# Second layer norm's statistics moved into the last pair sums, with one-hot work and final scaling re-split across Pool, ACT and DVE

A Trainium2 kernel in raw Bass, reviewed for correctness before it was run.

## The reference

~~~python
import numpy as np
import jax
import jax.numpy as jnp
def _softmax(x, axis=-1):
    return jax.nn.softmax(x, axis=axis)
def _gelu(x):
    return jax.nn.gelu(x, approximate=True)
def _silu(x):
    return jax.nn.silu(x)
def _sigmoid(x):
    return jax.nn.sigmoid(x)
def _layernorm(x, axis=-1, eps=1e-05):
    m = jnp.mean(x, axis=axis, keepdims=True)
    v = jnp.var(x, axis=axis, keepdims=True)
    return (x - m) / jnp.sqrt(v + eps)
def _scatter_add(tgt, idx, src, axis=0):
    return tgt.at[idx].add(src)
def _segment_sum(src, seg, n):
    return jax.ops.segment_sum(src, seg, n)
kernel_name = 'mk_gnn_resnorm_d2_gnn_r8_28f723'
def setup_inputs(seed: int=0):
    np.random.seed(seed)
    _w = jnp.asarray
    def _rec_inputs():
        import jax
        import jax.numpy as jnp
        _gk = jax.random.key(seed)
        x = -0.000202 + 1 * jax.random.normal(jax.random.fold_in(_gk, 1), (6250, 128), jnp.float32)
        src = jax.random.randint(jax.random.fold_in(_gk, 2), (100000,), 0, 6250, jnp.int32)
        dst = jnp.minimum((6250 * jax.random.uniform(jax.random.fold_in(_gk, 3), (100000,)) ** 2.0).astype(jnp.int32), 49999)
        _o = jnp.argsort(dst, stable=True)
        src = src[_o]
        dst = dst[_o]
        edge_weight = jax.random.uniform(jax.random.fold_in(_gk, 12), (100000,), jnp.float32, 0.0, 0.999999)
        return (x, src, dst, edge_weight)
    x, src, dst, edge_weight = _rec_inputs()
    def _L0_gnn_setup():
        import jax, jax.numpy as jnp
        import numpy as np
        N_NODES = 6250
        N_EDGES = 100000
        D_IN = 128
        U = 128
        H = 128
        key = jax.random.key(seed)
        ks = jax.random.split(key, 8)
        s = lambda d: 1.0 / np.sqrt(d)
        x = jax.random.normal(ks[0], (N_NODES, D_IN), dtype=jnp.float32)
        edge_index = jax.random.randint(ks[1], (2, N_EDGES), 0, N_NODES, dtype=jnp.int64)
        W1 = jax.random.normal(ks[2], (D_IN, U), dtype=jnp.float32) * s(D_IN)
        b1 = jax.random.normal(ks[3], (U,), dtype=jnp.float32) * 0.01
        W2 = jax.random.normal(ks[4], (2 * U, H), dtype=jnp.float32) * s(2 * U)
        b2 = jax.random.normal(ks[5], (H,), dtype=jnp.float32) * 0.01
        W3 = jax.random.normal(ks[6], (H, H), dtype=jnp.float32) * s(H)
        b3 = jax.random.normal(ks[7], (H,), dtype=jnp.float32) * 0.01
        return {'x': x, 'edge_index': edge_index, 'W1': W1, 'b1': b1, 'W2': W2, 'b2': b2, 'W3': W3, 'b3': b3}
    _L0_gnn_all = _L0_gnn_setup()
    _L0_gnn_in = {k: v for k, v in _L0_gnn_all.items() if k in ('W1', 'b1', 'W2', 'b2', 'W3', 'b3')}
    del _L0_gnn_all
    def _L1_gnn_setup():
        import jax, jax.numpy as jnp
        import numpy as np
        N_NODES = 12500
        N_EDGES = 200000
        D_IN = 128
        D_OUT = 128
        key = jax.random.key(seed)
        k1, k2, k3, k4 = jax.random.split(key, 4)
        X = jax.random.normal(k1, (N_NODES, D_IN), dtype=jnp.float32)
        edge_index = jax.random.randint(k2, (2, N_EDGES), 0, N_NODES, dtype=jnp.int32)
        edge_values = jax.random.uniform(k3, (N_EDGES,), dtype=jnp.float32)
        W = jax.random.normal(k4, (D_OUT, D_IN), dtype=jnp.float32) * 0.01
        b = jnp.zeros((D_OUT,), dtype=jnp.float32)
        return {'X': X, 'edge_index': edge_index, 'edge_values': edge_values, 'W': W, 'b': b}
    _L1_gnn_all = _L1_gnn_setup()
    _L1_gnn_in = {k: v for k, v in _L1_gnn_all.items() if k in ('W', 'b')}
    del _L1_gnn_all
    return {'x': x, 'src': src, 'dst': dst, 'edge_weight': edge_weight, 'L0_gnn_W1': _L0_gnn_in['W1'], 'L0_gnn_b1': _L0_gnn_in['b1'], 'L0_gnn_W2': _L0_gnn_in['W2'], 'L0_gnn_b2': _L0_gnn_in['b2'], 'L0_gnn_W3': _L0_gnn_in['W3'], 'L0_gnn_b3': _L0_gnn_in['b3'], 'L1_gnn_W': _L1_gnn_in['W'], 'L1_gnn_b': _L1_gnn_in['b']}
def reference(x, src, dst, edge_weight, L0_gnn_W1, L0_gnn_b1, L0_gnn_W2, L0_gnn_b2, L0_gnn_W3, L0_gnn_b3, L1_gnn_W, L1_gnn_b):
    import jax
    import jax.numpy as jnp
    def _L0_gnn_ref(x, edge_index, W1, b1, W2, b2, W3, b3):
        import jax, jax.numpy as jnp
        import numpy as np
        N_NODES = 6250
        N_EDGES = 100000
        D_IN = 128
        U = 128
        H = 128
        h = x @ W1 + b1
        src = edge_index[0]
        dst = edge_index[1]
        h_i = h[dst]
        h_j = h[src]
        e = jnp.concatenate([h_i, h_j - h_i], axis=-1)
        m = jax.nn.relu(e @ W2 + b2)
        m = jax.nn.relu(m @ W3 + b3)
        out = jax.ops.segment_max(m, dst, num_segments=N_NODES)
        return jax.nn.relu(out)
    def _L1_gnn_ref(X, edge_index, edge_values, W, b):
        import jax, jax.numpy as jnp
        import numpy as np
        N_NODES = 12500
        N_EDGES = 200000
        D_IN = 128
        D_OUT = 128
        dst = edge_index[0]
        src = edge_index[1]
        msgs = edge_values[:, None] * X[src]
        AX = jax.ops.segment_sum(msgs, dst, num_segments=X.shape[0])
        return jnp.einsum('nd,od->no', AX, W) + b
    edge_index = jnp.stack([src, dst])
    x = _layernorm(x + _L0_gnn_ref(x, edge_index, L0_gnn_W1, L0_gnn_b1, L0_gnn_W2, L0_gnn_b2, L0_gnn_W3, L0_gnn_b3), axis=-1)
    x = _layernorm(x + _L1_gnn_ref(x, edge_index, edge_weight, L1_gnn_W, L1_gnn_b), axis=-1)
    return x
_drawn_inputs = setup_inputs
def setup_inputs(seed=0):
    import zlib
    import numpy as np
    out = dict(_drawn_inputs(seed))
    spreads = {'L1_gnn_b': (0.0, 0.1)}
    factors = {'L0_gnn_b1': 8.0, 'L0_gnn_b2': 8.0, 'L0_gnn_b3': 5.819}
    for name, (base, spread) in spreads.items():
        noise = np.random.default_rng([zlib.crc32(name.encode()), seed]).standard_normal(out[name].shape)
        drawn = base * np.exp(spread * noise) if base else spread * noise
        out[name] = jnp.asarray(drawn.astype(out[name].dtype))
    for name, factor in factors.items():
        out[name] = (out[name] * factor).astype(out[name].dtype)
    return out
~~~

## The kernel before

This version passed the check below.

Parts that the change does not touch are left out, as marked.

~~~python
import concourse.bass as bass
from concourse import mybir
from contextlib import ExitStack
P = 128
D = 128
N = 6250
E = 100000
H = -(-N // P)
NP = P * H
HX = -(-H // 4) * 4
GT = 4
GE = GT * P
TA = 2 * GT
PA = 98
T = PA * TA
EP = T * P
G = T // GT
UN = 4
IT = G // UN
RING = 3 * UN
RB = 6
AHEAD = 4
LATE = 2
EARLY = 3
AT = 4
ATS = RING // AT
HOT_DVE = 16
FARS = 3
HOT_ACT = 49 - HOT_DVE
TF = -(-E // P)
BEAT = 5
PACE = 7
STOCK = 7
ITR = G // RING
EPA = TA * P
LASTN = N - (H - 1) * P
LASTE = E - (PA - 1) * EPA
CH = 7
CN = CH * P
NORM = [8, 8, 8, 8, 8, 6, 3]
NC = len(NORM)
XL = 16
NBK = H
SL = 3
CK = 2
FR = P
K = T // CK
GK = GT // CK
SLOTS = SL * FR
KW = D + 1
RW = 400
RD = SL * KW + 1
NF = K
NX = NBK + 1
USED = (CK * P + (SL - 1) * NBK) // SL
NPAIR = (K * USED + NBK * (P - 1)) // P
PU = 20
PL = 10
PS = 5
AHEAD = 4
RR = 3 * UN
RS = RR // GK
SLOT_STEPS = 3
SB = 4
ST = SB * GT
NV = 6
PERM_LAG = 6
PERM_STEPS = 4
RELS = 8192
ROUND = 12582912.0
THIRD = 1.0 / 3.0
NB = -(-H // GT)
LO = 64
DEFER = 5
PASSED = (T - 2 * ST) * NV // 2 // D
WIDE = LO + NX
SPLIT = 4
EPS = 1e-5
WEIGHTS, CONSTS = 6, 14
assert sum(NORM) == H and SPLIT * CH % GT == 0 and H == CH * CH and G % UN == 0 and USED < FR and NF <= NPAIR and NPAIR + NX <= 4 * P and RR % (2 * GK) == 0 and G % SB == 0 and RING % SB == 0 and N < RELS and 0 < LASTE <= EPA and 0 < LASTN <= P
ALU = mybir.AluOpType
ACT = mybir.ActivationFunctionType
AX_X = mybir.AxisListType.X
# ... lines 84 to 86 left out
BF = mybir.dt.bfloat16
def gnn_kernel(nc, x, src, dst, edge_weight, W1, b1, W2, b2, W3, b3, WL, bL, out):
    ds = bass.ds
    IOA = bass.IndirectOffsetOnAxis
    with ExitStack() as ctx:
        def sb(name, shape, dt=F32):
            return ctx.enter_context(nc.sbuf_tensor(name, shape, dt))
        def psum(name, shape):
            return ctx.enter_context(nc.psum_tensor(name, shape, F32))
        def sem(name):
            return ctx.enter_context(nc.semaphore(name))
        def dram(name, shape, dt=F32):
            return nc.dram_tensor(name, shape, dt, kind="Internal").ap()
# ... lines 100 to 172 left out
        x1 = q_sb
        compact_T = [a.rearrange("p h d -> p (h d)") for a in (q_sb, x_sb)]
        tile_of = sb("tile_of", [P, H])
        tile_i = sb("tile_i", [P, H], I32)
        tile_less = sb("tile_less", [P, 2, CH, TA])
        tile_in = sb("tile_in", [P, H])
        below = sb("below", [P, H])
        start = sb("start", [P, H + 1])
        full = sb("full", [P, H])
        in_col = sb("in_col", [P, H])
        col_full = sb("col_full", [P, H])
        col_off = sb("col_off", [P, H])
        col_off_i = sb("col_off_i", [P, HX], I32)
        end_i = sb("end_i", [P, H], I32)
        part = sb("part", [P, 2, max(NORM), 6])
        mv = sb("mv", [P, H, 2])
        std = sb("std", [P, H])
        rstd = sb("rstd", [P, H])
        shift_by = sb("shift_by", [P, H])
        eps = sb("eps", [P, 1])
        row_bc = sb("row_bc", [P, RB, 2 * GE], U8)
        win = sb("win", [P, UN, GT, D])
        oh = sb("oh", [P, 2, GE])
        junk = sb("junk", [P, GT, P])
        blk_oh = sb("blk_oh", [P, 2, GT, NBK], BF)
        third = sb("third", [P, GK * NBK])
        rows3 = sb("rows3", [P, GK, NBK + 1])
        first_b = sb("first_b", [P, 2, GK, NBK + 1], BF)
        _, picked = (scratch[:, k * GT * NBK:(k + 1) * GT * NBK].rearrange("p (t b) -> p t b", b=NBK) for k in range(2))
        many = whole[0:NX, 4 * HX * D:4 * HX * D + K]
        firsts, step_hi = (whole[0:WIDE, 4 * HX * D + k * K:4 * HX * D + (k + 1) * K] for k in (1, 2))
# ... lines 204 to 260 left out
        COUNT, MANY = GT * NBK, GT * NBK + GK * NBK
# ... lines 262 to 266 left out
        VALS = MANY + GK
        VG = GK * SL * NV
# ... lines 269 to 322 left out
        def runs(i, r, n=UN):
            return not isinstance(i, int) or 0 <= n * i + r < G
        def old(i, r, n=UN):
            return not isinstance(i, int) or n * i + r >= 0
        def turn_of(i, r):
            return RING // SB * i + r // SB
        ROWS0 = [len(range(r, G, RB)) for r in range(RB)]
        WINS0 = [len(range(r, G, UN)) for r in range(UN)]
        PAIRS0 = [16 * (ROWS0[r] + (IT if r < UN else 0)) for r in range(RB)] + [16 * (GT * WINS0[r] + GK * IT) for r in range(UN)]
        def on_act(r):
            return r % 4 != 3
        def by_act(i, r):
            return sum(map(on_act, range(PU))) * i + sum(map(on_act, range(r)))
        by_pool = lambda cols: range((cols.start + cols.stop + 1) // 2, cols.stop)
        by_scalar = lambda cols: range(cols.start, by_pool(cols).start)
        def batch(b):
            return range(b * GT, min(H, (b + 1) * GT))
        tiles = tab.rearrange("(f p) w -> f p w", p=P)
        node = lambda a: a.rearrange("(h p) d -> p h d", p=P)
        block = ctx.enter_context(nc.Block())
        @block.gpsimd
        def _(pool):
            nc.gpsimd.memset(ident[:], 0.0).then_inc(consts_a, 1)
            nc.gpsimd.memset(shift[:], 0.0).then_inc(consts_a, 1)
            nc.gpsimd.memset(corner[:], 0.0).then_inc(consts_a, 1)
            nc.gpsimd.memset(ones[:], 1.0).then_inc(consts_a, 1)
            nc.gpsimd.memset(eps[:], EPS).then_inc(consts_a, 1)
            nc.gpsimd.memset(three_b[:], 0.0).then_inc(consts_a, 1)
            kw = dict(allow_small_or_imprecise_dtypes=True)
            nc.gpsimd.iota(chunk_at[:], pattern=[[CN, CH]], base=0, channel_multiplier=0, **kw).then_inc(consts, 1)
            nc.gpsimd.iota(iota_n[:], pattern=[[1, CN]], base=0, channel_multiplier=0, **kw).then_inc(consts, 1)
            nc.gpsimd.iota(lasts_i[:, TA:TA + 1], pattern=[[0, 1]], base=0, channel_multiplier=TA, **kw).then_inc(consts, 1)
            nc.gpsimd.iota(node_id[:], pattern=[[P, H]], base=0, channel_multiplier=1, **kw).then_inc(consts, 1)
            nc.gpsimd.iota(iota_p[:], pattern=[[0, 1]], base=0, channel_multiplier=1, **kw).then_inc(consts, 1)
            nc.gpsimd.iota(iota_f[:], pattern=[[1, P]], base=0, channel_multiplier=0, **kw).then_inc(consts, 1)
            pool.wait_ge(consts_a, 6)
            nc.gpsimd.affine_select(out=ident[:], in_=ident[:], compare_op=ALU.not_equal, fill=1.0, base=0,
                                    pattern=[[-1, P]], channel_multiplier=1).then_inc(consts, 1)
# ... lines 361 to 370 left out
            nc.gpsimd.affine_select(out=corner[:], in_=corner[:], compare_op=ALU.not_equal, fill=1.0, base=1 - P,
                                    pattern=[[1, P]], channel_multiplier=P).then_inc(consts, 1)
            pool.wait_ge(consts, CONSTS - 1)
            nc.gpsimd.affine_select(out=diff[:], in_=ident[:], compare_op=ALU.not_equal, fill=-1.0, base=-1,
                                    pattern=[[1, P]], channel_multiplier=-1).then_inc(consts, 1)
            pool.wait_ge(wt_ld, 16 * WEIGHTS)
            nc.gpsimd.tensor_tensor(wpq[:, 0, :], w2[:, 0, :], w2[:, 1, :], ALU.subtract).then_inc(wpq_done, 1)
            nc.gpsimd.tensor_copy(wpq[:, 1, :], w2[:, 1, :]).then_inc(wpq_done, 1)
            beats = {1: (wT_ps, 2), 2: (wf_ps, 1), 8: (pq_ps, 2 * (HX // GT)), 9: (start_next, 1)}
            beats.update({k: (xT_ps, 2 * k - 1) for k in range(3, 8)})
            pool.wait_ge(dst_st, 16)
            for c in range(CH):
                k = c % len(edge_rows)
                pool.wait_ge(tile_found, c + 1)
                if c >= len(edge_rows):
                    pool.wait_ge(counted, c - len(edge_rows) + 1)
                for h in range(CH):
                    if (c * CH + h) % BEAT == 0 and (c * CH + h) // BEAT in beats:
                        pool.wait_ge(*beats[(c * CH + h) // BEAT])
                    pool.indirect_dma_start(edge_rows[k][:, h, :], None, dst_tab[:, :],
                                            IOA(ap=tile_i[:, c * CH + h:c * CH + h + 1], axis=0)).then_inc(tile_rows[k], 16)
            pool.wait_ge(q_st, 16 * (HX // GT))
            pool.wait_ge(rel_ready, 1)
            pool.wait_ge(tr_copied, 1)
            for g in range(G):
                if g >= STOCK:
                    pool.wait_ge(m1_done, g - STOCK + 1)
                for j in range(min(GT, TF - GT * g)):
                    t = GT * g + j
                    if 0 < t and t % 2 == 0 and PACE * (t // 2) <= H:
                        pool.wait_ge(placed, PACE * (t // 2))
                    elif g < STOCK and t % 2 == 0 and t > 0:
                        pool.wait_ge(p_ev, t - 2 * (H // PACE))
                    pool.indirect_dma_start(qg[:, g % RING, j, :], None, q_tab[:, :], IOA(ap=src_ti[:, t:t + 1], axis=0)).then_inc(q_ld[g % RING], 16)
            for s in range(UN):
                pool.wait_ge(run_st[s], 16 * IT)
            pool.wait_ge(perm_ready, G - 3 * SB + 1)
            beats = {20: (x1_sum, 1), 24: (x1_sum, 2), 26: (rstd_done, 2), 28: (x1_sum, 3), 30: (rstd_done, 3), 36: (x1_sum, 4),
                     38: (rstd_done, 4), 44: (x1_sum, 5), 46: (rstd_done, 5)}
            for h in range(H):
                if h in beats:
                    pool.wait_ge(*beats[h])
                if h == PASSED:
                    pool.wait_ge(vals_ps, G)
                pool.indirect_dma_start(rows[:, h, :], None, seg_tab[:, :],
                                        IOA(ap=end_i[:, h:h + 1], axis=0)).then_inc(seg_ld[chunk_of[h]], 16)
            pool.wait_ge(fat_zero, 1)
            pool.wait_ge(zero_st, 16 * (NPAIR - NF + NX))
            for u in range(G // 2):
                if u + 1 < G // 2:
                    pool.wait_ge(fat_ps, 2 * GK * (u + 2))
                pool.wait_ge(at_ev, 2 * u // AT + 1)
                pool.wait_ge(keys_done, 2 * u + 2)
                for k in range(2 * GK * u, 2 * GK * (u + 1)):
                    pool.wait_ge(fat_ev, k + 1)
                    pool.indirect_dma_start(tab[:, :], IOA(ap=row_at[0:FR, k:k + 1], axis=0), fat[0:FR, k % RR, :], None).then_inc(fat_st[k // GK % RS], 16)
            for c, cols in enumerate(norm_cols):
                pool.wait_ge(rstd_done, NC + c + 1)
                for k in by_pool(cols):
                    last = nc.gpsimd.tensor_scalar(acc[:, k, :], acc[:, k, :], rstd[:, k:k + 1], shift_by[:, k:k + 1], ALU.mult, ALU.add)
                last.then_inc(out_pool, 1)
        @block.sync
        def _(sp):
            ev = lambda a: a[0:(PA - 1) * EPA].rearrange("(p j) -> p j", j=EPA)
            tail = lambda a: a[(PA - 1) * EPA:E].rearrange("(a j) -> a j", a=1)
            cut = 96
            sp.dma_start(dst_i[0:cut, :], ev(dst)[0:cut, :]).then_inc(dst_ld, 16)
            sp.wait_ge(pads_set, 2)
            sp.dma_start(prev_i[1:PA, :], ev(dst)[:, EPA - 1:EPA], allow_slow_non_contiguous=True).then_inc(dst_ld, 16)
            sp.dma_start(dst_i[cut:PA - 1, :], ev(dst)[cut:PA - 1, :]).then_inc(dst_ld, 16)
            sp.dma_start(dst_i[PA - 1:PA, 0:LASTE], tail(dst)).then_inc(dst_ld, 16)
            sp.wait_ge(tabs_ready, 1)
# ... lines 443 to 482 left out
            def p_store(b):
                sp.wait_ge(p_ev, b + 1)
                sp.dma_start(p_tab.rearrange("(h p) d -> p h d", p=P)[:, b * GT:(b + 1) * GT, :], p_sb[:, b * GT:(b + 1) * GT, :]
                             ).then_inc(x_ld[b] if b < UN else p_st, 16)
            sp.wait_ge(base_ld, 32)
            for b in range(UN):
# ... lines 489 to 530 left out
            def xw_store(b):
                sp.wait_ge((xw_even, xw_odd)[b % 2], b // 2 + 1)
                sp.dma_start(xw_tab.rearrange("(h p) d -> p h d", p=P)[:, b * GT:(b + 1) * GT, :], xw[:, b * GT:(b + 1) * GT, :]
                             ).then_inc(x_ld[b] if b < UN else xw_st, 16)
            for g in range(UN, 2 * UN):
                sp.wait_ge(pick_done, g - UN + 1)
# ... lines 537 to 551 left out
                    for g in (2 * u + UN, 2 * u + UN + 1):
                        chunks(g)
                if 0 < u and u + 3 < G // 2:
                    sp.wait_ge(pick_done, 2 * (u + 1) + 2)
                    for g in (2 * u + UN + 2, 2 * u + UN + 3):
                        rows1(g)
            for s in range(RS):
                sp.wait_ge(fat_st[s], 16 * GK * len(range(s, G, RS)))
            def pair_rows(i, r):
                if old(i, r - PL, PU):
                    sp.wait_ge(sum_ps, grp(i, r - PL, PU) + 1)
                    sp.sem_inc(sp_waited, 1)
                sp.dma_start(loaded[:, r % PL, 0:RD], tiles[ds(grp(i, r, PU), 1)].rearrange("a p w -> (a p) w")[:, 0:RD]).then_inc(pair_ld[r % PL], 16)
            for r in range(PU):
                pair_rows(0, r)
            with sp.Fori(1, NPAIR // PU) as i:
                for r in range(PU):
                    pair_rows(i, r)
            for r in range(NPAIR % PU):
                pair_rows(NPAIR // PU, r)
            for c, cols in enumerate(norm_cols):
                sp.wait_ge(out_done, c + 1)
                sp.wait_ge(out_pool, c + 1)
                end = min(cols.stop, H - 1)
                sp.dma_start(node(out[cols.start * P:end * P, :]), acc[:, cols.start:end, :]).then_inc(out_st, 16)
            sp.dma_start(out[(H - 1) * P:N, :], acc[0:LASTN, H - 1, :]).then_inc(out_st, 16)
            sp.wait_ge(out_st, 16 * (NC + 1))
        @block.scalar
        def _(act):
            for sbuf, a in ((w1[:], W1), (w2[:], W2.rearrange("(k p) d -> p k d", p=P)), (wl[:], WL)):
                act.dma_start(sbuf, a).then_inc(wt_ld, 16)
            act.dma_start(x_sb[:, 0:XL, :], node(x[0:XL * P, :])).then_inc(x_ld[0], 16)
            for k, a in enumerate((b1, b2, b3)):
                act.dma_start(bias[:, k:k + 1], a.rearrange("(p a) -> p a", a=1)).then_inc(wt_ld, 16)
            act.wait_ge(wT_ps, 2)
            nc.scalar.activation(wT[:, :, :], z_ps[:, 0, 0:2 * D].rearrange("p (k d) -> p k d", d=D), ACT.Copy).then_inc(wT_sb, 1)
            def xT_copy(k):
                act.wait_ge(xT_ps, k + 1)
# ... lines 590 to 599 left out
            nc.scalar.activation(wf[:, :, :], z_ps[:, 1, 0:2 * D].rearrange("p (k d) -> p k d", d=D), ACT.Copy).then_inc(wf_sb, 1)
            nc.scalar.activation(bias12[:], z_ps[:, 1, 2 * D:2 * D + 1], ACT.Identity, bias=bias[:, 1:2]).then_inc(wf_sb, 1)
            act.dma_start(w3[:], W3).then_inc(late_ld, 16)
            act.dma_start(bl_bc[:], bL.rearrange("(a d) -> a d", a=1).to_broadcast([P, D])).then_inc(late_ld, 16)
# ... lines 604 to 627 left out
            def relu_1(i, r):
                s = r % 2
                act.wait_ge(m1_done, grp(i, r) + 1)
                if old(i, r - 2):
                    act.wait_ge(z_done, grp(i, r - 2) + 1)
                nc.scalar.activation(m1[:, s, :], m1_ps[:, s, :], ACT.Relu, bias=bias12[:]).then_inc(relu1, 1)
            def relu_2(i, r):
                s = r % 2
                act.wait_ge(z_done, grp(i, r) + 1)
                nc.scalar.activation(z_ps[:, s, :], z_ps[:, s, :], ACT.Relu, bias=bias[:, 2:3]).then_inc(relu2, 1)
            def run_copy(i, r):
                act.wait_ge(t_done, grp(i, r) + 1)
# ... lines 640 to 658 left out
            for r in range(4):
                step0(IT, r)
            def roots(n, c):
                act.wait_ge(var_done, n * NC + c + 1)
                cols = norm_cols[c]
                nc.scalar.activation(std[:, cols], mv[:, cols, 1], ACT.Sqrt, bias=eps[:]).then_inc(std_done, 1)
            def place_far(h):
                if h >= HOT_DVE + FARS:
                    act.wait_ge(act_hot, h - FARS - HOT_DVE + 1)
                nc.scalar.activation(scratch[:, h % FARS * P:(h % FARS + 1) * P], iota_f[:], ACT.Abs, bias=in_col[:, h:h + 1], scale=-1.0).then_inc(far_done, 1)
            def place_hot(h):
                act.wait_ge(far_done, h - HOT_DVE + 1)
                nc.scalar.activation(hot[h], scratch[:, h % FARS * P:(h % FARS + 1) * P], ACT.Relu, bias=1.0, scale=-1.0).then_inc(act_hot, 1)
            act.wait_ge(m1_done, G)
            act.wait_ge(t_done, G)
# ... lines 674 to 686 left out
            for c, cols in enumerate(norm_cols[:EARLY]):
                roots(0, c)
                act.wait_ge(rstd_done, c + 1)
                for h in range(cols.start, cols.stop):
                    last = nc.scalar.activation(x1[:, h, :], x1_sums[:, h, :], ACT.Identity, bias=shift_by[:, h:h + 1], scale=rstd[:, h:h + 1])
# ... lines 692 to 706 left out
            def row_at_ev(i, r):
                act.wait_ge(at_ps, ATS * i + r // AT + 1)
                nc.scalar.activation(row_at[0:FR, ds(GK * grp(i, r, RING), AT * GK)], at_bank[r // AT], ACT.Identity, bias=iota_p[0:FR, :]).then_inc(at_ev, 1)
            def fat_copy(i, r):
                for c in range(GK):
# ... lines 712 to 729 left out
            for r in range(G - RING * ITR):
                step1(ITR, r)
            def key_far(i, r):
                act.wait_ge(pair_ld[r % PL], PAIRS0[r % PL] + 16 * (PU // PL * i + r // PL + 1))
                if old(i, r - PS, PU):
                    act.wait_ge(sum_ps, grp(i, r - PS, PU) + 1)
                key = SL * KW - 1
                nc.scalar.activation(far[:, r % PS, :], iota_f[:], ACT.Abs, bias=loaded[:, r % PL, key:key + 1], scale=-1.0).then_inc(far_done, 1)
            def key_hot(i, r):
                act.wait_ge(far_done, HOT_ACT + by_act(i, r) + 1)
                nc.scalar.activation(node_hot[:, r % PS, SL - 1, :], far[:, r % PS, :], ACT.Relu, bias=1.0, scale=-1.0).then_inc(act_hot, 1)
            def third_hots(i, n):
                for r in range(n + 1):
                    if r < n and on_act(r):
                        key_far(i, r)
                    if r > 0 and on_act(r - 1):
                        key_hot(i, r - 1)
            third_hots(0, PU)
            with act.Fori(1, NPAIR // PU) as i:
                third_hots(i, PU)
            third_hots(NPAIR // PU, NPAIR % PU)
            for c in range(NC + 1):
                if c < NC:
                    roots(1, c)
                if c >= 1:
                    act.wait_ge(rstd_done, NC + c)
                    for k in by_scalar(norm_cols[c - 1]):
                        last = nc.scalar.activation(acc[:, k, :], acc[:, k, :], ACT.Identity, bias=shift_by[:, k:k + 1], scale=rstd[:, k:k + 1])
                    last.then_inc(out_done, 1)
        @block.vector
        def _(dve):
            chain = [0]
            def link(ins):
                chain[0] += 1
                ins.then_inc(dve_own, 1)
                dve.wait_ge(dve_own, chain[0])
            V = nc.vector
            V.memset(prev_i[:], -1).then_inc(pads_set, 1)
            V.memset(dst_i[96:PA, LASTE:], N).then_inc(pads_set, 1)
            V.memset(src_i[96:PA, LASTE:], N).then_inc(pads_set, 1)
            V.memset(w_a[96:PA, LASTE:], 0.0).then_inc(pads_set, 1)
            V.memset(x_sb[:, H - 1:HX, :], 0.0).then_inc(pads_set, 1)
            V.memset(zeros[:], 0.0).then_inc(pads_set, 1)
            V.memset(col_off_i[:, H:], 0)
# ... lines 774 to 790 left out
            def node_partition(c):
# ... lines 792 to 795 left out
                V.scalar_tensor_tensor(node_oh[0:PA, s, 0:CN], iota_n[0:PA, :], last_c[:, c:c + 1], above[0:PA, s, 0:CN],
                                       ALU.is_le, ALU.mult).then_inc(node_oh_done, 1)
            def node_tile(c):
                cols = slice(c * CH, (c + 1) * CH)
# ... lines 800 to 814 left out
            link(V.tensor_scalar(opens[:], cont[:], -1.0, 1.0, ALU.mult, ALU.add))
            V.tensor_tensor_scan(cid[:], opens[:], opens[:], 0.0, ALU.add, ALU.max).then_inc(opens_done, 1)
            dve.wait_ge(src_ld, 48)
            V.tensor_copy(src_f[:], src_i[:]).then_inc(src_ready, 1)
# ... lines 819 to 842 left out
            def places(n, a, b, known):
                new = slice((0, SPLIT * CH + CH)[n], known)
                cols = slice(a, b)
                dve.wait_ge(counted, -(-known // CH))
                V.scalar_tensor_tensor(start[:, new], tile_of[:, new], float(P), below[:, new], ALU.mult, ALU.add).then_inc(start_done, 1)
                dve.wait_ge(start_next, n + 1)
                V.tensor_tensor(full[:, cols], end_ps[:, cols], start[:, cols], ALU.is_gt).then_inc(full_done, 1)
# ... lines 850 to 854 left out
                link(V.scalar_tensor_tensor(in_col[:, cols], in_col_ps[:, cols], 1.0, full[:, cols], ALU.add, ALU.mult))
                V.tensor_scalar(in_col[:, cols], in_col[:, cols], -1.0, None, ALU.add).then_inc(places_done, 1)
                dve.wait_ge(places_done, n + 1)
            def one_hots(columns):
                for h in columns:
                    V.tensor_scalar(hot[h], iota_f[:], in_col[:, h:h + 1], None, ALU.is_equal).then_inc(hot_done, 1)
            def by_tile(n, outs):
                dve.wait_ge(tr_out, n + 1)
# ... lines 863 to 877 left out
            def one_hot(i, r):
                s = r % 2
                dve.wait_ge(row_ld[r % RB], 16 * (RING // RB * i + r // RB + 1))
                if old(i, r - 2, RING):
                    dve.wait_ge(m1_done, grp(i, r - 2, RING) + 1)
                V.tensor_scalar(oh[:, s, :], row_bc[:, r % RB, 0:GE], iota_p[:], None, ALU.is_equal).then_inc(oh_done, 1)
            def block_hot(i, r):
                s = r % 2
                if old(i, r - 2, RING):
                    dve.wait_ge(slot_ps, grp(i, r - 2, RING) + 1)
                V.tensor_tensor(blk_oh[:, s, :, :], iota_f[:, 0:NBK].unsqueeze(1).to_broadcast([P, GT, NBK]),
                                blk_t[:, ds(GT * grp(i, r, RING), GT)].unsqueeze(2).to_broadcast([P, GT, NBK]), ALU.is_equal).then_inc(blk_done, 1)
            def rows_of(i, r):
                s = r % 2
                dve.wait_ge(slot_ps, grp(i, r, RING) + 1)
                V.tensor_scalar(third[:], s_ps[:, s, COUNT:COUNT + GK * NBK], THIRD, ROUND, ALU.mult, ALU.add).then_inc(slot_step, 1)
            def firsts_of(i, r):
                step = SLOT_STEPS * grp(i, r, RING)
# ... lines 896 to 901 left out
                V.tensor_tensor_scan(first_b[:, r % 2, :, :].rearrange("p c b -> p (c b)"), keep[:, :, :].rearrange("p c b -> p (c b)"),
                                     rows3[:, :, :].rearrange("p c b -> p (c b)"), 0.0, ALU.mult, ALU.add).then_inc(first_done, 1)
            def slots_of(i, r):
                s = r % 2
# ... lines 906 to 1026 left out
            for r in range(left - DEFER, left + PERM_LAG + SB + 1):
                sums_of(ITR - 1, r)
                values_of(ITR - 1, r)
            def moments(c, v):
                for h in range(NORM[c]):
                    last = V.bn_stats(part[:, c % 2, h, :], v[:, h, :])
                link(last)
                for h in range(NORM[c]):
                    last = V.bn_aggr(mv[:, norm_cols[c].start + h, :], part[:, c % 2, h, :])
                last.then_inc(var_done, 1)
            def scales(n, c):
                cols = norm_cols[c]
                dve.wait_ge(std_done, n * NC + c + 1)
                link(V.reciprocal(rstd[:, cols], std[:, cols]))
                V.scalar_tensor_tensor(shift_by[:, cols], mv[:, cols, 0], -1.0, rstd[:, cols], ALU.mult, ALU.mult).then_inc(rstd_done, 1)
            dve.wait_ge(m1_done, G)
            dve.wait_ge(t_done, G)
# ... lines 1044 to 1061 left out
            link(V.tensor_scalar(begin[:], begin_bank, float(FR), None, ALU.mult))
            V.tensor_scalar(moved[:], moved[:], begin[:, :], None, ALU.add).then_inc(moved_done, 1)
            V.tensor_tensor(turn[:], begin_bank, last_f[:], ALU.add).then_inc(turn_done, 1)
            dve.wait_ge(turn_done, 1)
            V.tensor_scalar(passed[:], iota_n[0:NX, 0:NPAIR], turn[:, :], None, ALU.is_ge).then_inc(turn_done, 1)
            dve.wait_ge(vals_in, 2 * G // SB)
            link(V.tensor_copy(comb_i[:], slot_vals[:, :, 0]))
# ... lines 1069 to 1079 left out
            V.tensor_scalar(acc_at[:], passed_bank[0:1, :], float(NBK - 1), float(P), ALU.min, ALU.mult)
            V.tensor_scalar(end_at[:], end_bank, -1.0, 0.0, ALU.add, ALU.max).then_inc(pairs_done, 1)
            for k, bank in enumerate(rel_banks):
                dve.wait_ge(rel_ps, k + 1)
                n = min(GE, -(-SL * K // P) * P - k * GE)
                V.tensor_copy(rel_rows[:, k * GE:k * GE + n], bank[:, 0:n]).then_inc(rel_rows_done, 1)
            for c, cols in enumerate(norm_cols):
                dve.wait_ge(seg_ld[c], 16 * NORM[c])
                for h in range(cols.start, cols.stop):
                    last = V.scalar_tensor_tensor(x1_sums[:, h, :], rows[:, h, :], full[:, h:h + 1], x_sb[:, h, :], ALU.mult, ALU.add)
# ... lines 1090 to 1093 left out
                if c >= EARLY:
                    dve.wait_ge(rstd_done, c + 1)
                    for h in range(cols.start, cols.stop):
                        last = V.tensor_scalar(x1[:, h, :], x1_sums[:, h, :], rstd[:, h:h + 1], shift_by[:, h:h + 1], ALU.mult, ALU.add)
# ... lines 1098 to 1126 left out
            def bias_added(c):
                cols = norm_cols[c]
                V.tensor_tensor(acc[:, cols, :], acc[:, cols, :], bl_bc[:, :].unsqueeze(1).to_broadcast([P, NORM[c], D]), ALU.add).then_inc(res_done, 1)
            dve.wait_ge(x1_done, EARLY)
            dve.wait_ge(x1_late, NC - EARLY)
            for r in range(UN):
                picks(0, r)
# ... lines 1134 to 1142 left out
            dve.wait_ge(xw_ps, HX // GT)
            V.memset(fat[:, :, SL * KW:], 0.0).then_inc(fat_zero, 1)
            for r in range(LATE):
                keys(0, r)
            for r in range(UN, RING):
                step1(0, r)
                if r < UN + UN:
                    bias_added(r - UN)
            with dve.Fori(1, ITR) as i:
                for r in range(RING):
                    step1(i, r)
            for r in range(G - RING * ITR + LATE):
                step1(ITR, r)
            for c in range(UN, NC):
                bias_added(c)
            dve.wait_ge(res_done, NC)
            def pair_hot(i, r):
                dve.wait_ge(pair_ld[r % PL], PAIRS0[r % PL] + 16 * (PU // PL * i + r // PL + 1))
                if old(i, r - PS, PU):
                    dve.wait_ge(sum_ps, grp(i, r - PS, PU) + 1)
                n = SL - on_act(r)
                V.tensor_tensor(node_hot[:, r % PS, 0:n, :], iota_f[:, :].unsqueeze(1).to_broadcast([P, n, P]),
                                loaded[:, r % PL, 0:n * KW].rearrange("p (q w) -> p q w", w=KW)[:, :, D:KW].to_broadcast([P, n, P]),
                                ALU.is_equal).then_inc(node_hot_done, 1)
            def pair_add(i, r, at):
                dve.wait_ge(sum_ps, grp(i, r, PU) + 1)
                if old(i, r - 1, PU):
                    dve.wait_ge(sum_done, grp(i, r, PU))
                V.tensor_tensor(acc_cols[:, ds(at, D)], acc_cols[:, ds(at, D)], sum_bank[r % PS], ALU.add).then_inc(sum_done, 1)
            def blocks_at(first, n):
                _, at = nc.values_load_multi_w_load_instructions(
                    acc_at[0:1, ds(first, n)], engines=bass.OrderedEngineSet([mybir.EngineType.DVE]), min_val=0, max_val=(NBK - 1) * D,
                    skip_runtime_bounds_check_because="a pair's block of nodes is one of the 49")
                return at
            def pairs(i, n, ahead):
                at = blocks_at(PU * i, n)
                for r in range(n):
                    if r + AHEAD < n + ahead:
                        pair_hot(i, r + AHEAD)
                    pair_add(i, r, at[r])
            dve.wait_ge(fat_ps, K)
            for r in range(AHEAD):
                pair_hot(0, r)
            pairs(0, PU, AHEAD)
            with dve.Fori(1, NPAIR // PU) as i:
                pairs(i, PU, AHEAD)
            pairs(NPAIR // PU, NPAIR % PU, 0)
            dve.wait_ge(sum_done, NPAIR)
            for c in range(NC + 1):
                if c < NC:
                    moments(c, acc[:, norm_cols[c], :])
                if c >= 1:
                    scales(1, c - 1)
        @block.tensor
        def _(pe):
            mm = nc.tensor.matmul
            pe.wait_ge(consts, CONSTS)
            def node_lasts(c):
                pe.wait_ge(node_oh_done, c + 1)
                if c >= 2:
                    pe.wait_ge(tile_found, c - 1)
                for h in range(CH):
                    for a in range(2):
                        last = mm(lasts_v(c)[:, h, :], lhsT=node_oh[0:PA, c % 2, h * P:(h + 1) * P], rhs=lasts_b[:, a, :], start=a == 0, stop=a == 1)
                last.then_inc(lasts_ps, 1)
            def x_transposed(k):
                if k * GT % XL == 0:
                    pe.wait_ge(x_ld[k * GT // XL], 16)
                if k >= 2:
# ... lines 1212 to 1237 left out
            mm(z_ps[:, 1, 0:2 * D], lhsT=wT[:, 0, :], rhs=wpq[:, :, :].rearrange("p k d -> p (k d)"), start=True, stop=True)
            mm(z_ps[:, 1, 2 * D:2 * D + 1], lhsT=w2[:, 0, :], rhs=bias[:, 0:1], start=True, stop=True).then_inc(wf_ps, 1)
            for k in range(2, HX // GT + 3, 2):
                for c in (k, k + 1):
# ... lines 1242 to 1267 left out
            def place(stage, b):
# ... lines 1269 to 1271 left out
                else:
                    pe.wait_ge(hot_done, H + min(HOT_DVE, batch(b)[-1] + 1))
                    if batch(b)[-1] >= HOT_DVE:
                        pe.wait_ge(act_hot, batch(b)[-1] + 1 - HOT_DVE)
# ... lines 1276 to 1444 left out
            pe.wait_ge(step_done, 1)
            pe.wait_ge(xw_even, (HX // GT + 1) // 2)
            pe.wait_ge(xw_odd, HX // GT // 2)
            for r in range(RING):
                step1(0, r)
            with pe.Fori(1, ITR) as i:
                for r in range(RING):
                    step1(i, r)
            for r in range(G - RING * ITR):
                step1(ITR, r)
            def pair_sum(i, r):
                pe.wait_ge(node_hot_done, grp(i, r, PU) + 1)
                if old(i, r - PS, PU):
                    pe.wait_ge(sum_done, grp(i, r - PS, PU) + 1)
                for q in range(SL):
                    if q == SL - 1 and on_act(r):
                        pe.wait_ge(act_hot, HOT_ACT + by_act(i, r) + 1)
                    last = mm(sum_bank[r % PS], lhsT=node_hot[:, r % PS, q, :], rhs=loaded[:, r % PL, q * KW:q * KW + D], start=q == 0, stop=q == SL - 1)
                last.then_inc(sum_ps, 1)
            pe.wait_ge(fat_ev, K)
            for r in range(PU):
                pair_sum(0, r)
            with pe.Fori(1, NPAIR // PU) as i:
                for r in range(PU):
                    pair_sum(i, r)
            for r in range(NPAIR % PU):
                pair_sum(NPAIR // PU, r)
_INS = ["x", "src", "dst", "edge_weight", "L0_gnn_W1", "L0_gnn_b1", "L0_gnn_W2", "L0_gnn_b2", "L0_gnn_W3", "L0_gnn_b3",
        "L1_gnn_W", "L1_gnn_b"]
def kernel(**inputs):
    import numpy as np
    import concourse.bacc as bacc
    from concourse.bass_utils import run_bass_kernel_spmd
    nc = bacc.Bacc("TRN2", target_bir_lowering=False, num_devices=1)
    arrays, args = {}, []
    for name in _INS:
        a = np.ascontiguousarray(inputs[name])
        arrays[f"in_{name}_dram"] = a
        args.append(nc.dram_tensor(f"in_{name}_dram", a.shape, mybir.dt.from_np(a.dtype), kind="ExternalInput").ap())
    out = nc.dram_tensor("out_dram", (N, D), F32, kind="ExternalOutput").ap()
    gnn_kernel(nc, *args, out)
    r = run_bass_kernel_spmd(nc, [arrays], core_ids=[0])
    return r.results[0]["out_dram"]
~~~

## The change

The pair loop now stops at trip `TURNS`, and the last `ENDS` pairs are unrolled so that the second layer norm of the first 16 node blocks can start inside them. A block's `bn_stats` runs at pair `FIRST_END + 2 * b`, by which time no pair can still add to that block. To make room on the Vector engine, Pool builds the slot-1 one-hot of the pair after each such block. After the sums, ACT and Pool scale the first five chunks while DVE scales the last two.

~~~diff
--- before.py
+++ after.py
@@ -21,8 +21,10 @@
 RB = 6
 AHEAD = 4
 LATE = 2
 EARLY = 3
+INSIDE = 2
+SHARED = 5
 AT = 4
 ATS = RING // AT
 HOT_DVE = 16
 FARS = 3
@@ -184,8 +186,9 @@
         col_off = sb("col_off", [P, H])
         col_off_i = sb("col_off_i", [P, HX], I32)
         end_i = sb("end_i", [P, H], I32)
         part = sb("part", [P, 2, max(NORM), 6])
+        part_in = sb("part_in", [P, INSIDE * max(NORM), 6])
         mv = sb("mv", [P, H, 2])
         std = sb("std", [P, H])
         rstd = sb("rstd", [P, H])
         shift_by = sb("shift_by", [P, H])
@@ -334,8 +337,16 @@
         def by_act(i, r):
             return sum(map(on_act, range(PU))) * i + sum(map(on_act, range(r)))
         by_pool = lambda cols: range((cols.start + cols.stop + 1) // 2, cols.stop)
         by_scalar = lambda cols: range(cols.start, by_pool(cols).start)
+        FIRST_END = (K * USED + P - 1) // P
+        TURNS = (FIRST_END - 1) // PU
+        ENDS = NPAIR - PU * TURNS
+        in_turn = {FIRST_END + 2 * b - PU * TURNS: b for b in range(INSIDE * NORM[0])}
+        def on_pool(r):
+            return r - 1 in in_turn
+        def by_pools(r):
+            return sum(map(on_pool, range(r)))
         def batch(b):
             return range(b * GT, min(H, (b + 1) * GT))
         tiles = tab.rearrange("(f p) w -> f p w", p=P)
         node = lambda a: a.rearrange("(h p) d -> p h d", p=P)
@@ -423,9 +434,15 @@
                 pool.wait_ge(keys_done, 2 * u + 2)
                 for k in range(2 * GK * u, 2 * GK * (u + 1)):
                     pool.wait_ge(fat_ev, k + 1)
                     pool.indirect_dma_start(tab[:, :], IOA(ap=row_at[0:FR, k:k + 1], axis=0), fat[0:FR, k % RR, :], None).then_inc(fat_st[k // GK % RS], 16)
-            for c, cols in enumerate(norm_cols):
+            for r in range(ENDS):
+                if on_pool(r):
+                    pool.wait_ge(pair_ld[r % PL], PAIRS0[r % PL] + 16 * (PU // PL * TURNS + r // PL + 1))
+                    pool.wait_ge(sum_ps, grp(TURNS, r - PS, PU) + 1)
+                    nc.gpsimd.tensor_scalar(node_hot[:, r % PS, 1, :], iota_f[:], loaded[:, r % PL, KW + D:KW + D + 1], None, ALU.is_equal).then_inc(out_pool, 1)
+            pool.wait_ge(sum_done, NPAIR)
+            for c, cols in enumerate(norm_cols[:SHARED]):
                 pool.wait_ge(rstd_done, NC + c + 1)
                 for k in by_pool(cols):
                     last = nc.gpsimd.tensor_scalar(acc[:, k, :], acc[:, k, :], rstd[:, k:k + 1], shift_by[:, k:k + 1], ALU.mult, ALU.add)
                 last.then_inc(out_pool, 1)
@@ -563,16 +580,19 @@
                     sp.sem_inc(sp_waited, 1)
                 sp.dma_start(loaded[:, r % PL, 0:RD], tiles[ds(grp(i, r, PU), 1)].rearrange("a p w -> (a p) w")[:, 0:RD]).then_inc(pair_ld[r % PL], 16)
             for r in range(PU):
                 pair_rows(0, r)
-            with sp.Fori(1, NPAIR // PU) as i:
+            with sp.Fori(1, TURNS) as i:
                 for r in range(PU):
                     pair_rows(i, r)
-            for r in range(NPAIR % PU):
-                pair_rows(NPAIR // PU, r)
+            for r in range(ENDS):
+                pair_rows(TURNS, r)
             for c, cols in enumerate(norm_cols):
-                sp.wait_ge(out_done, c + 1)
-                sp.wait_ge(out_pool, c + 1)
+                if c < SHARED:
+                    sp.wait_ge(out_done, c + 1)
+                    sp.wait_ge(out_pool, by_pools(ENDS) + c + 1)
+                else:
+                    sp.wait_ge(res_done, NC + c - SHARED + 1)
                 end = min(cols.stop, H - 1)
                 sp.dma_start(node(out[cols.start * P:end * P, :]), acc[:, cols.start:end, :]).then_inc(out_st, 16)
             sp.dma_start(out[(H - 1) * P:N, :], acc[0:LASTN, H - 1, :]).then_inc(out_st, 16)
             sp.wait_ge(out_st, 16 * (NC + 1))
@@ -744,19 +764,25 @@
                         key_far(i, r)
                     if r > 0 and on_act(r - 1):
                         key_hot(i, r - 1)
             third_hots(0, PU)
-            with act.Fori(1, NPAIR // PU) as i:
+            with act.Fori(1, TURNS) as i:
                 third_hots(i, PU)
-            third_hots(NPAIR // PU, NPAIR % PU)
-            for c in range(NC + 1):
-                if c < NC:
-                    roots(1, c)
-                if c >= 1:
-                    act.wait_ge(rstd_done, NC + c)
-                    for k in by_scalar(norm_cols[c - 1]):
-                        last = nc.scalar.activation(acc[:, k, :], acc[:, k, :], ACT.Identity, bias=shift_by[:, k:k + 1], scale=rstd[:, k:k + 1])
-                    last.then_inc(out_done, 1)
+            for r in range(ENDS + 1):
+                if r < ENDS and on_act(r):
+                    key_far(TURNS, r)
+                if r > 0 and on_act(r - 1):
+                    key_hot(TURNS, r - 1)
+                if r - 4 in in_turn and (in_turn[r - 4] + 1) % NORM[0] == 0:
+                    roots(1, in_turn[r - 4] // NORM[0])
+            act.wait_ge(sum_done, NPAIR)
+            for c in range(SHARED):
+                act.wait_ge(rstd_done, NC + c + 1)
+                for k in by_scalar(norm_cols[c]):
+                    last = nc.scalar.activation(acc[:, k, :], acc[:, k, :], ACT.Identity, bias=shift_by[:, k:k + 1], scale=rstd[:, k:k + 1])
+                last.then_inc(out_done, 1)
+                if c + INSIDE < NC:
+                    roots(1, c + INSIDE)
         @block.vector
         def _(dve):
             chain = [0]
             def link(ins):
@@ -1160,8 +1186,12 @@
                 dve.wait_ge(pair_ld[r % PL], PAIRS0[r % PL] + 16 * (PU // PL * i + r // PL + 1))
                 if old(i, r - PS, PU):
                     dve.wait_ge(sum_ps, grp(i, r - PS, PU) + 1)
                 n = SL - on_act(r)
+                if isinstance(i, int) and i == TURNS and on_pool(r):
+                    if n == SL:
+                        V.tensor_scalar(node_hot[:, r % PS, SL - 1, :], iota_f[:], loaded[:, r % PL, SL * KW - 1:SL * KW], None, ALU.is_equal)
+                    n = 1
                 V.tensor_tensor(node_hot[:, r % PS, 0:n, :], iota_f[:, :].unsqueeze(1).to_broadcast([P, n, P]),
                                 loaded[:, r % PL, 0:n * KW].rearrange("p (q w) -> p q w", w=KW)[:, :, D:KW].to_broadcast([P, n, P]),
                                 ALU.is_equal).then_inc(node_hot_done, 1)
             def pair_add(i, r, at):
@@ -1183,17 +1213,41 @@
             dve.wait_ge(fat_ps, K)
             for r in range(AHEAD):
                 pair_hot(0, r)
             pairs(0, PU, AHEAD)
-            with dve.Fori(1, NPAIR // PU) as i:
+            with dve.Fori(1, TURNS) as i:
                 pairs(i, PU, AHEAD)
-            pairs(NPAIR // PU, NPAIR % PU, 0)
+            stats_at = {}
+            for r in range(ENDS):
+                if r % PU == 0:
+                    at = blocks_at(PU * TURNS + r, min(PU, ENDS - r))
+                if r + AHEAD < ENDS:
+                    pair_hot(TURNS, r + AHEAD)
+                pair_add(TURNS, r, at[r % PU])
+                if r in in_turn:
+                    b = in_turn[r]
+                    chain[0] += 1
+                    stats_at[b] = chain[0]
+                    V.bn_stats(part_in[:, b, :], acc[:, b, :]).then_inc(dve_own, 1)
+                if r - 1 in in_turn:
+                    b = in_turn[r - 1]
+                    dve.wait_ge(dve_own, stats_at[b])
+                    last = V.bn_aggr(mv[:, b, :], part_in[:, b, :])
+                    if b + 1 == norm_cols[chunk_of[b]].stop:
+                        last.then_inc(var_done, 1)
+                if r - 6 in in_turn and (in_turn[r - 6] + 1) % NORM[0] == 0:
+                    scales(1, in_turn[r - 6] // NORM[0])
             dve.wait_ge(sum_done, NPAIR)
-            for c in range(NC + 1):
-                if c < NC:
-                    moments(c, acc[:, norm_cols[c], :])
-                if c >= 1:
+            for c in range(INSIDE, NC):
+                moments(c, acc[:, norm_cols[c], :])
+                if c > INSIDE:
                     scales(1, c - 1)
+            scales(1, NC - 1)
+            for c in range(SHARED, NC):
+                dve.wait_ge(rstd_done, NC + c + 1)
+                for k in range(norm_cols[c].start, norm_cols[c].stop):
+                    last = V.tensor_scalar(acc[:, k, :], acc[:, k, :], rstd[:, k:k + 1], shift_by[:, k:k + 1], ALU.mult, ALU.add)
+                last.then_inc(res_done, 1)
         @block.tensor
         def _(pe):
             mm = nc.tensor.matmul
             pe.wait_ge(consts, CONSTS)
@@ -1456,20 +1510,22 @@
                 pe.wait_ge(node_hot_done, grp(i, r, PU) + 1)
                 if old(i, r - PS, PU):
                     pe.wait_ge(sum_done, grp(i, r - PS, PU) + 1)
                 for q in range(SL):
+                    if q == 1 and isinstance(i, int) and i == TURNS and on_pool(r):
+                        pe.wait_ge(out_pool, by_pools(r) + 1)
                     if q == SL - 1 and on_act(r):
                         pe.wait_ge(act_hot, HOT_ACT + by_act(i, r) + 1)
                     last = mm(sum_bank[r % PS], lhsT=node_hot[:, r % PS, q, :], rhs=loaded[:, r % PL, q * KW:q * KW + D], start=q == 0, stop=q == SL - 1)
                 last.then_inc(sum_ps, 1)
             pe.wait_ge(fat_ev, K)
             for r in range(PU):
                 pair_sum(0, r)
-            with pe.Fori(1, NPAIR // PU) as i:
+            with pe.Fori(1, TURNS) as i:
                 for r in range(PU):
                     pair_sum(i, r)
-            for r in range(NPAIR % PU):
-                pair_sum(NPAIR // PU, r)
+            for r in range(ENDS):
+                pair_sum(TURNS, r)
 _INS = ["x", "src", "dst", "edge_weight", "L0_gnn_W1", "L0_gnn_b1", "L0_gnn_W2", "L0_gnn_b2", "L0_gnn_W3", "L0_gnn_b3",
         "L1_gnn_W", "L1_gnn_b"]
 def kernel(**inputs):
     import numpy as np
~~~

## The check

The check is the build for the chip, then a run in the instruction-level simulator with its race detector on. The run must end, and the outputs must be finite and agree with the reference within bounds. The ways it can end:

A. it passes
B. a data race: two accesses to the same memory (SBUF, PSUM or DRAM) that nothing orders, a PSUM bank conflict among them
C. a semaphore race: a wait that different increments can meet, or an increment or clear that is not ordered with a wait and can change what the wait sees
D. deadlock or hang: instructions wait on each other for ever, whether the build finds the cycle, the simulator stops, or the run times out
E. NaN or inf turns up in an output or on the way
F. wrong values: finite, but they differ from the reference by more than the check allows
G. a read of memory that was never written or still holds another tile's data, or an access out of bounds
H. the build refuses the kernel: no space, an operand or instruction that the hardware rules do not allow, or a check of the builder such as low-precision accumulation
I. the chip stops the program with an error

## The review, before the run

**Constants.** H = NBK = 49, K = 392, USED = 354 // 3 = 118 and NPAIR = 52479 // 128 = 409. FIRST_END = 46383 // 128 = 362, TURNS = 361 // 20 = 18 and ENDS = 409 - 360 = 49. `in_turn` has keys 2, 4, ..., 32 for b = 0..15, so `on_pool(r)` is true for r = 3, 5, ..., 33.

**Block finished before its statistics.** Blocks 0..b fill at most (46256 + 127(b+1)) // 128 <= 362 + b pairs. Their last pair index is therefore at most 361 + b. Before `bn_stats` at pair 362 + 2b, `pair_add` has waited `sum_done` for all earlier adds. Safe for any data.

**`dve_own`.** `stats_at[b]` is the chain count at that `bn_stats`. At r = 22 the `link` in `scales` comes one count later, and the wait at r = 23 is already met. Safe. `part_in` has 16 private slots and is written once each.

**`var_done`, `std_done`, `rstd_done`.** The aggregate of block 7 is at DVE r = 17, `roots(1, 0)` at ACT r = 20 and `scales(1, 0)` at DVE r = 22. DVE r = 17 needs ACT only up to r = 18, so there is no cycle. Chunk 1 runs at 33, 36 and 38 in the same way. After the sums, ACT issues `roots(1, c + INSIDE)` early enough for every `scales`.

**Output counts.** Pool gives 16 + 5 increments of `out_pool`, and SP waits for `by_pools(ENDS) + c + 1`. `res_done` goes from NC to NC + 2, matching the two late chunks. Safe.

**`loaded` and `pair_ld`.** 360 is a multiple of PL, PS and 4, so slots and counts continue correctly for r up to 48. SP reloads a slot only after `sum_ps`. PE gives that increment after waiting for Pool, so Pool's read is covered.

**`node_hot`, the least trusted place.** For pairs given to Pool, DVE must leave slot 1 alone. The guard is `if isinstance(i, int) and i == TURNS and on_pool(r)`. However, `pair_hot` runs AHEAD = 4 pairs early.

In `with dve.Fori(1, TURNS) as i: pairs(i, PU, AHEAD)`, the last trip is i = 17, and it calls `pair_hot(i, 4)` to `pair_hot(i, 23)`. These are pairs 344 to 363. The unrolled tail starts with `pair_hot(TURNS, r + AHEAD)` at r = 0, which is pair 364. So pairs 360..363 get their one-hots inside the loop, where `i` is a register value and the guard is false.

Pair 363 is r = 3 of the tail, and `on_pool(3)` is true. In the loop it is r = 23. Since 23 % 4 = 3, `on_act` is false and n = 3, so DVE writes `node_hot[:, 3, 0:3, :]`. Pool also writes `node_hot[:, 3, 1, :]` for r = 3.

DVE waits for `pair_ld[3]` and `sum_ps` >= 359. Pool waits for the same `pair_ld[3]` count and `grp(TURNS, -2, PU) + 1` = 359. Neither waits for `node_hot_done` or `out_pool` from the other. The two writes become ready together on two engines with nothing between them.

PE waits for both before it reads, and both write the same one-hot values, so the numbers would be right. The write-write pair is still unordered, and a race detector sees it. From r = 5 on, the tail's `pair_hot` takes the guarded path, so only this pair overlaps.

**Other `node_hot` reuse.** Pool's write at r follows PE's read at r - 5 through `sum_ps`. DVE's write at r + 5 waits for PE, which waited for `out_pool`. Safe.

**Build.** `part_in` adds 384 bytes per partition. The tail adds three static `blocks_at` loads, which leans on register allocation. Pool touches no PSUM. No refusal is evident. The formulas are unchanged.

Chances: A 8%, B 81%, C 3%, D 2%, E 0.5%, F 1%, G 1%, H 3%, I 0.5%.

Forecast: B

## The result

The version failed with a data race.

~~~text
RaceCondition: Single-core race (core 0)
WRITE(whole) without proper synchronization with prior op WRITE(whole) which is Pool instruction #1300, but this WRITE is only synchronized with Pool instructions through #27.
Prior Instruction I-4831 :  PL TensorScalarPtr wait:S[sum_ps]>=359 out=[dt.float32@whole_set+7936:[[28160, 128], [1, 128]]] in=[dt.float32@iota_f_set:[[128, 128], [1, 128]], dt.float32@whole_set+2513:[[28160, 128], [1, 1]]] op0=AluOpType.is_equal reverse0=False op1=AluOpType.bypass reverse1=False apply_transpose=False is_tensor_scalar_addr=False is_scalar_tensor_tensor=False is_tensor_tensor_scan=False negate_second_output=False  update:S[out_pool]++1
Current Instruction I-21599 : DVE TensorTensor wait:S[sum_ps]>=R[DVE_tmp_21586] out=[dt.float32@whole_set+7808:[[28160, 128], [1, 384]]] in=[dt.float32@iota_f_set:[[128, 128], [0, 3], [1, 128]], dt.float32@whole_set+2384:[[28160, 128], [129, 3], [0, 128]]] op=AluOpType.is_equal  update:S[node_hot_done]++1
  F
~~~

## The repair

A later version passed the same check. Against the failing version:

~~~diff
--- before.py
+++ after.py
@@ -16,19 +16,19 @@
 EP = T * P
 G = T // GT
 UN = 4
 IT = G // UN
 RING = 3 * UN
 RB = 6
 AHEAD = 4
 LATE = 2
 EARLY = 3
-INSIDE = 2
+INSIDE = 3
 SHARED = 5
 AT = 4
 ATS = RING // AT
 HOT_DVE = 16
 FARS = 3
 HOT_ACT = 49 - HOT_DVE
 TF = -(-E // P)
 BEAT = 5
 PACE = 7
@@ -335,21 +335,21 @@
         def on_act(r):
             return r % 4 != 3
         def by_act(i, r):
             return sum(map(on_act, range(PU))) * i + sum(map(on_act, range(r)))
         by_pool = lambda cols: range((cols.start + cols.stop + 1) // 2, cols.stop)
         by_scalar = lambda cols: range(cols.start, by_pool(cols).start)
         FIRST_END = (K * USED + P - 1) // P
         TURNS = (FIRST_END - 1) // PU
         ENDS = NPAIR - PU * TURNS
-        in_turn = {FIRST_END + 2 * b - PU * TURNS: b for b in range(INSIDE * NORM[0])}
+        in_turn = {FIRST_END + 15 * b // 8 - PU * TURNS: b for b in range(INSIDE * NORM[0])}
         def on_pool(r):
-            return r - 1 in in_turn
+            return r >= AHEAD and r - 1 in in_turn
         def by_pools(r):
             return sum(map(on_pool, range(r)))
         def batch(b):
             return range(b * GT, min(H, (b + 1) * GT))
         tiles = tab.rearrange("(f p) w -> f p w", p=P)
         node = lambda a: a.rearrange("(h p) d -> p h d", p=P)
         block = ctx.enter_context(nc.Block())
         @block.gpsimd
         def _(pool):
@@ -1228,21 +1228,22 @@
                     chain[0] += 1
                     stats_at[b] = chain[0]
                     V.bn_stats(part_in[:, b, :], acc[:, b, :]).then_inc(dve_own, 1)
                 if r - 1 in in_turn:
                     b = in_turn[r - 1]
                     dve.wait_ge(dve_own, stats_at[b])
                     last = V.bn_aggr(mv[:, b, :], part_in[:, b, :])
                     if b + 1 == norm_cols[chunk_of[b]].stop:
                         last.then_inc(var_done, 1)
-                if r - 6 in in_turn and (in_turn[r - 6] + 1) % NORM[0] == 0:
+                if r - 6 in in_turn and (in_turn[r - 6] + 1) % NORM[0] == 0 and in_turn[r - 6] + 1 < INSIDE * NORM[0]:
                     scales(1, in_turn[r - 6] // NORM[0])
             dve.wait_ge(sum_done, NPAIR)
+            scales(1, INSIDE - 1)
             for c in range(INSIDE, NC):
                 moments(c, acc[:, norm_cols[c], :])
                 if c > INSIDE:
                     scales(1, c - 1)
             scales(1, NC - 1)
             for c in range(SHARED, NC):
                 dve.wait_ge(rstd_done, NC + c + 1)
                 for k in range(norm_cols[c].start, norm_cols[c].stop):
                     last = V.tensor_scalar(acc[:, k, :], acc[:, k, :], rstd[:, k:k + 1], shift_by[:, k:k + 1], ALU.mult, ALU.add)
~~~

## Which parts matter

Each of these was run through the same check:

- only the part of the repair at lines 25 to 25 (from `INSIDE = 2`) of the failing version: failed with a data race, as before
- only the part of the repair at lines 344 to 346 (from `in_turn = {FIRST_END + 2 * b - PU * TURNS: b for b in range(INSIDE * N`) of the failing version: passed the check
- only the part of the repair at lines 1237 to 1240 (from `if r - 6 in in_turn and (in_turn[r - 6] + 1) % NORM[0] == 0:`) of the failing version: failed with a data race, as before

## Why

**Fault.** The change gives slot 1 of some one-hots to Pool and tells the Vector engine to leave that slot alone. The two decisions do not cover the same pairs.

Pool decides per pair in the unrolled tail: `if on_pool(r):`, where `on_pool` is `return r - 1 in in_turn`. With FIRST_END = 362 and TURNS = 18, the first key of `in_turn` is 2, so Pool takes r = 3. That is pair 18 * 20 + 3 = 363.

The Vector engine decides in `pair_hot`: `if isinstance(i, int) and i == TURNS and on_pool(r):`. But `pairs` builds one-hots ahead: `pair_hot(i, r + AHEAD)` with AHEAD = 4. In the last trip of `with dve.Fori(1, TURNS) as i:`, i is 17 and the calls reach `pair_hot(i, 23)`, pair 17 * 20 + 23 = 363. There i is a loop register, so the guard is false. Since 23 % 4 = 3, `on_act` is false and n stays 3. The instruction writes slots 0, 1 and 2.

The tail's first call is `pair_hot(TURNS, 4)`, so the guard is false whenever pairs 360 to 363 are built. Of these, Pool takes only 363.

**How the message follows.**
- The Pool write waits `S[sum_ps]>=359`, which is 360 - 2 + 1 for r = 3.
- The DVE wait is `S[sum_ps]>=R[DVE_tmp_21586]`. A register threshold places it inside the loop.
- In the loop body r + AHEAD runs from 4 to 23. Only 23 has remainder 3 modulo PS and n = 3. In trip 17 its threshold is 340 + 18 + 1 = 359 as well.
- DVE writes 384 elements from +7808 and Pool writes 128 from +7936, which is 128 further on: slot 1. Pool's key at +2513 is KW = 129 past DVE's first key at +2384, the same pair's second key.

Trip 16's write through this instruction is pair 343. PE consumed it before `sum_ps` reached 359, so it is ordered before Pool. Trip 17's write is not: both engines are released by the same count and neither waits for the other.

**Repair.** Run alone, the part with `in_turn` and `on_pool` passed. The parts with INSIDE and with `scales` each still raced, so they are not the cure.

Inside the passing part, `return r >= AHEAD and r - 1 in in_turn` is the line that reasoning picks out. It makes `on_pool(3)` false, so the loop's three-slot write is the only writer for pair 363. The first pair left to Pool is built by the tail, where the guard works.

Pool's loop, PE's extra wait, SP's `by_pools(ENDS)` and DVE's guard all call the same function, so the counts move together. This removes the second writer; it does not merely silence the check.

The new spacing `15 * b // 8` still has key 2 for b = 0. By itself it should leave the race in place (not run). INSIDE = 3, the spacing and the moved `scales` place a third chunk's statistics inside the tail.

**Not settled.** The `r >= AHEAD` condition without the new spacing was not run. Nothing shows a chip run of either version.

## On a chip

Probably no wrong numbers: by the code, both engines write the same `is_equal` result from the same key, and PE waits for `node_hot_done` and `out_pool` before it reads slot 1. The Trainium skill's architecture overview calls unsynchronised access to one memory a real hazard, and only the PSUM case is described there as a hardware error; this is SBUF. No chip run is shown.

## The review in hindsight

The review was right, and the deciding step was to follow the lookahead across the loop boundary instead of reading the guard in place: "So pairs 360..363 get their one-hots inside the loop, where `i` is a register value and the guard is false." It then intersected those four pairs with `on_pool`, found only 363, and checked n = 3 from `on_act`. It also worked out that both sides wait for `sum_ps` at 359. The tool message shows 359 on the Pool side, a register on the DVE side, and slot 1 as the overlap.

It also kept apart two questions that are easy to merge: whether the values come out right, which it expected, and whether the two writes are ordered, which they are not. That is why it chose B and not F.

One claim is firmer than its support: "Safe for any data" about a block being complete before its `bn_stats`. The order in which rows are assigned to pairs is fixed partly in lines that are left out, so the bound rests on `FIRST_END` and the NPAIR formula. No run above contradicts it, and the repair takes the statistics slightly earlier and passes.

## What to carry to other kernels

When part of a software-pipelined producer's work moves to another engine, list which code copy produces each item: prologue, loop body or tail. Where a lookahead of k runs past the loop's end, as here, the first k items of the tail are produced in the last loop trip, where the index is a register and a build-time test for the tail's index, such as this guard, is false. Derive the hand-over condition from the producer's position, use one predicate for every engine's writes and counts, and check that each code copy which builds such an item really applies it. Two writers of equal values still count as a race in the check unless something orders them.
